# Split of the PSUM banks between the projection pool and the score pool, and the banks of the first MLP gate and up products

A Trainium2 kernel in raw Bass, reviewed for correctness before it was run.

## The reference

~~~python
import numpy as np
import jax
import jax.numpy as jnp
def _softmax(x, axis=-1):
    return jax.nn.softmax(x, axis=axis)
def _gelu(x):
    return jax.nn.gelu(x, approximate=True)
def _silu(x):
    return jax.nn.silu(x)
def _sigmoid(x):
    return jax.nn.sigmoid(x)
def _layernorm(x, axis=-1, eps=1e-05):
    m = jnp.mean(x, axis=axis, keepdims=True)
    v = jnp.var(x, axis=axis, keepdims=True)
    return (x - m) / jnp.sqrt(v + eps)
def _scatter_add(tgt, idx, src, axis=0):
    return tgt.at[idx].add(src)
def _segment_sum(src, seg, n):
    return jax.ops.segment_sum(src, seg, n)
kernel_name = 'mk_sandwich_d1_jaxref_r8_cf1b76'
def setup_inputs(seed: int=0):
    np.random.seed(seed)
    _w = jnp.asarray
    def _L0_attn_setup():
        import jax, jax.numpy as jnp
        import numpy as np
        BATCH, SEQ, D_MODEL, N_HEADS, D_HEAD = (2, 256, 256, 16, 128)
        ATTN_SCALE = np.sqrt(D_HEAD).astype(np.float32)
        IGNORE = jnp.float32(-100000.0)
        key = jax.random.key(seed)
        ks = jax.random.split(key, 5)
        init = 1.0 / np.sqrt(D_MODEL)
        return {'x': jax.random.normal(ks[0], (BATCH, SEQ, D_MODEL), jnp.float32), 'W_Q': jax.random.normal(ks[1], (N_HEADS, D_MODEL, D_HEAD), jnp.float32) * init, 'W_K': jax.random.normal(ks[2], (N_HEADS, D_MODEL, D_HEAD), jnp.float32) * init, 'W_V': jax.random.normal(ks[3], (N_HEADS, D_MODEL, D_HEAD), jnp.float32) * init, 'W_O': jax.random.normal(ks[4], (N_HEADS, D_HEAD, D_MODEL), jnp.float32) * init, 'b_Q': jnp.zeros((N_HEADS, D_HEAD), jnp.float32), 'b_K': jnp.zeros((N_HEADS, D_HEAD), jnp.float32), 'b_V': jnp.zeros((N_HEADS, D_HEAD), jnp.float32), 'b_O': jnp.zeros((D_MODEL,), jnp.float32)}
    _L0_attn_in = _L0_attn_setup()
    def _L0_ffn_setup():
        import jax, jax.numpy as jnp
        import numpy as np
        BLOCK_SIZE = 32
        HIDDEN_SIZE = 256
        MLP_DIM = 2048
        NVFP4_LUT = jnp.array([0.0, 0.5, 1.0, 1.5, 2.0, 3.0, 4.0, 6.0, 0.0, -0.5, -1.0, -1.5, -2.0, -3.0, -4.0, -6.0], dtype=jnp.float32)
        def dequant_nvfp4(W_packed, scales, block=BLOCK_SIZE):
            N = W_packed.shape[0]
            low = W_packed & 15
            high = W_packed >> 4 & 15
            idx = jnp.stack([low, high], axis=-1).reshape(N, -1)
            vals = NVFP4_LUT[idx]
            K = vals.shape[1]
            vals = vals.reshape(N, K // block, block) * scales[:, :, None]
            return vals.reshape(N, K)
        key = jax.random.key(seed)
        ks = jax.random.split(key, 7)
        x = jax.random.normal(ks[0], (4, 32, HIDDEN_SIZE), dtype=jnp.float32)
        gate_W_packed = jax.random.randint(ks[1], (MLP_DIM, HIDDEN_SIZE // 2), 0, 32, dtype=jnp.int32)
        gate_scales = jax.random.uniform(ks[2], (MLP_DIM, HIDDEN_SIZE // BLOCK_SIZE), dtype=jnp.float32) * 0.1 + 0.001
        up_W_packed = jax.random.randint(ks[3], (MLP_DIM, HIDDEN_SIZE // 2), 0, 32, dtype=jnp.int32)
        up_scales = jax.random.uniform(ks[4], (MLP_DIM, HIDDEN_SIZE // BLOCK_SIZE), dtype=jnp.float32) * 0.1 + 0.001
        down_W_packed = jax.random.randint(ks[5], (HIDDEN_SIZE, MLP_DIM // 2), 0, 32, dtype=jnp.int32)
        down_scales = jax.random.uniform(ks[6], (HIDDEN_SIZE, MLP_DIM // BLOCK_SIZE), dtype=jnp.float32) * 0.1 + 0.001
        return {'x': x, 'gate_W_packed': gate_W_packed, 'gate_scales': gate_scales, 'up_W_packed': up_W_packed, 'up_scales': up_scales, 'down_W_packed': down_W_packed, 'down_scales': down_scales}
    _L0_ffn_in = _L0_ffn_setup()
    _d = {'L0_attn_x': _L0_attn_in['x'], 'L0_attn_W_Q': _L0_attn_in['W_Q'], 'L0_attn_W_K': _L0_attn_in['W_K'], 'L0_attn_W_V': _L0_attn_in['W_V'], 'L0_attn_W_O': _L0_attn_in['W_O'], 'L0_attn_b_Q': _L0_attn_in['b_Q'], 'L0_attn_b_K': _L0_attn_in['b_K'], 'L0_attn_b_V': _L0_attn_in['b_V'], 'L0_attn_b_O': _L0_attn_in['b_O'], 'L0_ffn_gate_W_packed': _L0_ffn_in['gate_W_packed'], 'L0_ffn_gate_scales': _L0_ffn_in['gate_scales'], 'L0_ffn_up_W_packed': _L0_ffn_in['up_W_packed'], 'L0_ffn_up_scales': _L0_ffn_in['up_scales'], 'L0_ffn_down_W_packed': _L0_ffn_in['down_W_packed'], 'L0_ffn_down_scales': _L0_ffn_in['down_scales']}
    _x0 = _d['L0_attn_x']
    _d['L0_attn_x'] = jax.random.normal(jax.random.fold_in(jax.random.key(seed), 1), (16, 256, 256), dtype=_x0.dtype)
    del _x0
    return _d
def reference(L0_attn_x, L0_attn_W_Q, L0_attn_W_K, L0_attn_W_V, L0_attn_W_O, L0_attn_b_Q, L0_attn_b_K, L0_attn_b_V, L0_attn_b_O, L0_ffn_gate_W_packed, L0_ffn_gate_scales, L0_ffn_up_W_packed, L0_ffn_up_scales, L0_ffn_down_W_packed, L0_ffn_down_scales):
    def _L0_attn_ref(x, W_Q, W_K, W_V, W_O, b_Q, b_K, b_V, b_O):
        import jax, jax.numpy as jnp
        import numpy as np
        BATCH, SEQ, D_MODEL, N_HEADS, D_HEAD = (2, 256, 256, 16, 128)
        ATTN_SCALE = np.sqrt(D_HEAD).astype(np.float32)
        IGNORE = jnp.float32(-100000.0)
        q = jnp.einsum('bpd,hde->bphe', x, W_Q) + b_Q
        k = jnp.einsum('bpd,hde->bphe', x, W_K) + b_K
        v = jnp.einsum('bpd,hde->bphe', x, W_V) + b_V
        scores = jnp.einsum('bqhe,bkhe->bhqk', q, k) / ATTN_SCALE
        S = x.shape[1]
        causal = jnp.tril(jnp.ones((S, S), bool))
        scores = jnp.where(causal, scores, IGNORE)
        attn = jax.nn.softmax(scores, axis=-1)
        z = jnp.einsum('bkhe,bhqk->bqhe', v, attn)
        out = jnp.einsum('bqhe,hed->bqd', z, W_O) + b_O
        return out
    def _L0_ffn_ref(x, gate_W_packed, gate_scales, up_W_packed, up_scales, down_W_packed, down_scales):
        import jax, jax.numpy as jnp
        import numpy as np
        BLOCK_SIZE = 32
        HIDDEN_SIZE = 256
        MLP_DIM = 2048
        NVFP4_LUT = jnp.array([0.0, 0.5, 1.0, 1.5, 2.0, 3.0, 4.0, 6.0, 0.0, -0.5, -1.0, -1.5, -2.0, -3.0, -4.0, -6.0], dtype=jnp.float32)
        def dequant_nvfp4(W_packed, scales, block=BLOCK_SIZE):
            N = W_packed.shape[0]
            low = W_packed & 15
            high = W_packed >> 4 & 15
            idx = jnp.stack([low, high], axis=-1).reshape(N, -1)
            vals = NVFP4_LUT[idx]
            K = vals.shape[1]
            vals = vals.reshape(N, K // block, block) * scales[:, :, None]
            return vals.reshape(N, K)
        B, S, H = x.shape
        xt = x.reshape(B * S, H)
        Wg = dequant_nvfp4(gate_W_packed, gate_scales)
        Wu = dequant_nvfp4(up_W_packed, up_scales)
        Wd = dequant_nvfp4(down_W_packed, down_scales)
        gate = jnp.einsum('th,nh->tn', xt, Wg)
        up = jnp.einsum('th,nh->tn', xt, Wu)
        gelu = jnp.tanh(0.7978845608028654 * (gate + 0.044715 * gate ** 3)) * gate * 0.5 + gate * 0.5
        inter = gelu * up
        out = jnp.einsum('tn,hn->th', inter, Wd)
        return out.reshape(B, S, H)
    x = L0_attn_x
    x = x + _layernorm(_L0_attn_ref(_layernorm(x, axis=-1), L0_attn_W_Q, L0_attn_W_K, L0_attn_W_V, L0_attn_W_O, L0_attn_b_Q, L0_attn_b_K, L0_attn_b_V, L0_attn_b_O), axis=-1)
    x = x + _layernorm(_L0_ffn_ref(_layernorm(x, axis=-1), L0_ffn_gate_W_packed, L0_ffn_gate_scales, L0_ffn_up_W_packed, L0_ffn_up_scales, L0_ffn_down_W_packed, L0_ffn_down_scales), axis=-1)
    return x
_drawn_inputs = setup_inputs
def setup_inputs(seed=0):
    import zlib
    import numpy as np
    out = dict(_drawn_inputs(seed))
    spreads = {'L0_attn_b_Q': (0.0, 0.1),
     'L0_attn_b_K': (0.0, 0.1),
     'L0_attn_b_V': (0.0, 0.1),
     'L0_attn_b_O': (0.0, 0.1)}
    factors = {}
    for name, (base, spread) in spreads.items():
        noise = np.random.default_rng([zlib.crc32(name.encode()), seed]).standard_normal(out[name].shape)
        drawn = base * np.exp(spread * noise) if base else spread * noise
        out[name] = jnp.asarray(drawn.astype(out[name].dtype))
    for name, factor in factors.items():
        out[name] = (out[name] * factor).astype(out[name].dtype)
    return out
~~~

## The kernel before

This version passed the check below.

Parts that the change does not touch are left out, as marked.

~~~python
import concourse.bass as bass
from concourse import mybir
from contextlib import ExitStack
F32 = mybir.dt.float32
F32R = mybir.dt.float32r
I32 = mybir.dt.int32
F16 = mybir.dt.float16
ALU = mybir.AluOpType
ACT = mybir.ActivationFunctionType
P = 128
D = 256
KT = D // P
HEADS = 16
E = 128
SEQ = 256
CHUNK = 512
TT = CHUNK // P
TOKENS = 16 * SEQ
NCH = TOKENS // CHUNK
HG = 4
EPS = 1e-5
MASKED = -100000.0 * float(E) ** 0.5
SCALE = float(E) ** -0.5
MLP = 2048
NT = MLP // P
BLK = 32
PIECES = 3 * NT
GELU_C = 0.7978845608028654
GELU_A = 0.044715
def both(a, b, h):
    return (a, h), (b, h if a == "q" else h + 1)
PAIRS = [both("q", "k", 0), both("q", "k", 1), both("v", "v", 0), both("v", "v", 2),
         both("q", "k", 2), both("q", "k", 3)]
for h in range(0, HEADS - HG, HG):
    PAIRS += [both("o", "o", h), both("q", "k", h + 4), both("q", "k", h + 5), both("o", "o", h + 2),
              both("q", "k", h + 6), both("v", "v", h + 4), both("v", "v", h + 6),
              both("q", "k", h + 7)]
PAIRS += [both("o", "o", HEADS - HG), both("o", "o", HEADS - 2)]
FIRST_PAIRS = 6
def piece_of_step(n):
    c, j = n // HEADS, n % HEADS
    if c and j in W4_SLOTS:
        piece = (c - 1) * len(W4_SLOTS) + W4_SLOTS.index(j)
        return piece if piece < PIECES else None
    return None
def w4_place(unit):
    q, r = unit // 3, unit % 3
    return 4 * q + 2 * r if r < 2 else 2 * NT + 2 * q
def pairs_of_step(n):
    first = FIRST_PAIRS + 2 * n
    return range(first, min(first + 2, len(PAIRS)))
RAW = 2
FB, UB = 3, 3
W4_SLOTS = [1, 3, 5, 7, 9, 11, 13, 15]
X1_ROOTS, NEXT_ROOTS = 9, 13
class Tally:
    def __init__(self, sem, value=0):
        self.sem, self.value = sem, value
    def add(self, ins, by=1):
        ins.then_inc(self.sem, by)
        self.value += by
        return self.value
def split_count(kind, h):
    return 1 + [(kind, h) in pair for pair in PAIRS].index(True)
STEPS_ALL = NCH * HEADS
def step_plan(n):
    last = STEPS_ALL - 1
    if n == last:
        return [("gu", 0), ("T", n), ("out", n - 3), ("z", n - 2), ("pT", n - 1), ("gu", 1)]
    if n == last + 1:
        return [("out", n - 3), ("z", n - 2), ("pT", n - 1), ("gu", 2), ("out", n - 2),
                ("z", n - 1), ("gu", 3), ("out", n - 1)]
    values = [("v", t) for t in range(TT)]
    if n == 0:
        return [("q", 1), ("k", 1), ("scores", 0), *values[:2], ("T", 0), ("scores", 1)]
    if n == 1:
        return [("q", 2), ("k", 2), *values[2:], ("T", 1), ("pT", 0), ("scores", 2)]
    plan = [("q", n + 1), ("k", n + 1), ("T", n)]
    if n % HEADS == HEADS - 2:
        plan += [("xT", 0)]
    if n > 2:
        plan += [("out", n - 3)]
    if n % HEADS == HEADS - 2:
        plan += [("xT", 1)]
    if n > 1:
        plan += [("z", n - 2)]
    plan += [("pT", n - 1), ("scores", n + 1)]
    return plan + values if n % HG == 1 else plan
STEPS = [(n, kind, m) for n in range(STEPS_ALL + 1) for kind, m in step_plan(n)]
def vector_steps():
    for n in range(STEPS_ALL + 1):
        plan = step_plan(n)
        if n > 1 and ("scores", n + 1) in plan:
            plan.remove(("z", n - 2))
            plan.insert(plan.index(("scores", n + 1)) + 1, ("z", n - 2))
        yield from ((n, kind, m) for kind, m in plan)
FULLS = ("q", "k", "v", "z", "xT")
LAST_Z = ("z", STEPS_ALL - 1)
def whole(kind, m):
    return kind == "v" and m % 2 == 1
def full_key(n, kind, m):
    if kind == "xT":
        return (kind, n // HEADS + 1, m)
    if kind == "v":
        return (kind, n // HG, m)
    return (kind, m)
def full_places():
    place = {("xT", 0, 0): 0, ("xT", 0, 1): 1, ("q", 0): 2, ("k", 0): 3}
    gates, late, at = {}, [], len(place)
    for n, kind, m in STEPS:
        if kind == "gu" and m < 2:
            gates[m] = at
            at += 1
        elif kind in FULLS:
            key = full_key(n, kind, m)
            if kind == "z" and n == STEPS_ALL:
                at = place["z", m - 1] + FB
            if whole(kind, m):
                late.append(at)
            place[key] = at
            at += 1
    return place, gates, late
PLACE, GATES, LATE = full_places()
ORDER = {place: i for i, place in enumerate(sorted(PLACE.values()))}
SPLITS = {place: i for i, place in enumerate(sorted(set(PLACE.values()) - set(LATE)))}
COPIES = {place: i for i, place in enumerate(LATE)}
def bank_of(key):
    return PLACE[key] % FB
def nth(key):
    return ORDER[PLACE[key]] + 1
def split(key):
    return SPLITS[PLACE[key]] + 1
def copied(key):
    return COPIES[PLACE[key]] + 1
class Memory:
    def __init__(self, nc, ctx):
        def sb(name, shape, dt=F32):
            return ctx.enter_context(nc.sbuf_tensor(name, shape, dt))
        self.ident = sb("ident", [P, P])
        self.power = sb("power", [P, TT])
        self.stream = sb("stream", [P, TT, D])
        self.x_res = sb("x_res", [P, TT, D])
        self.xnT = [sb(f"xnT_{s}", [P, KT, CHUNK], F32R) for s in ("hi", "lo")]
        self.zT = [sb(f"zT_{s}", [P, CHUNK], F32R) for s in ("hi", "lo")]
        self.pT = [sb(f"pT_{s}", [P, 2, 2, P], F32R) for s in ("hi", "lo")]
        self.wqk_p = [sb(f"wqk_{s}", [P, HEADS, 2, KT, E], F32R) for s in ("hi", "lo")]
        self.wv_p = [sb(f"wv_{s}", [P, HEADS, KT, E], F32R) for s in ("hi", "lo")]
        self.wo_p = [sb(f"wo_{s}", [P, HEADS, D], F32R) for s in ("hi", "lo")]
        self.mask = sb("mask", [P, SEQ])
        self.raw = sb("w_raw", [P, RAW, 2, D])
        self.x_in = sb("x_in", [P, TT, D])
        self.qT = [[sb(f"qT{i}_{s}", [P, 2, P], F32R) for s in ("hi", "lo")] for i in range(2)]
        self.kT = [[sb(f"kT{i}_{s}", [P, CHUNK], F32R) for s in ("hi", "lo")] for i in range(2)]
        self.q_early = [sb(f"q_early{i}", [P, 2, P]) for i in range(2)]
        self.k_early = [sb(f"k_early{i}", [P, 2, P]) for i in range(2)]
        self.v = [sb(f"v_{s}", [P, TT // 2, HG * E], F32R) for s in ("hi", "lo")]
        self.v_late = sb("v_late", [P, TT // 2, HG * E])
        rows = sb("probs", [P, 2 * CHUNK])
        self.probs = [rows[:, b * 384:(b + 1) * 384] for b in range(2)]
        self.turned = sb("turned", [P, 4, 3, 2, 32])
        backs = sb("back", [P, 2, 4, 3, 2, 32])
        self.back = [backs[:, i] for i in range(2)]
        self.bias_q = sb("bias_q", [P, HEADS])
        self.bias_k = sb("bias_k", [P, HEADS])
        self.bias_v = sb("bias_v", [P, HEADS])
        self.bias_o = sb("bias_o", [P, 2])
        self.nmax = [[sb(f"nmax{i}{b}", [P, 2]) for b in range(2)] for i in range(2)]
        self.sums = [sb(f"sums{i}", [P, 4]) for i in range(2)]
        self.rsum = [sb(f"rsum{i}", [P, 4]) for i in range(2)]
        self.words = sb("words", [P, P], I32)
        self.spread = sb("spread", [P, P], I32)
        self.scale = sb("scale", [P, P])
        self.w4 = sb("w4", [P, 2, P])
        self.w4_hi = sb("w4_hi", [P, 2, P], F32R)
        self.stats = sb("stats", [P, TT, 6])
        self.mv = sb("mv", [P, TT, 2])
        self.var_eps = sb("var_eps", [P, TT])
        self.rstd = sb("rstd", [P, TT])
        raw = self.raw[:].rearrange("p a b d -> p (a b d)")
        self.th = [raw[:, i * CHUNK:(i + 1) * CHUNK] for i in range(2)]
        self.act_v = [rows[:, i * CHUNK:(i + 1) * CHUNK] for i in range(2)]
        self.iT = [*([p[:] for p in k] for k in self.kT), *([p[:, i, :] for p in self.v]
                                                            for i in range(2))]
        self.first_raw = [self.raw[:, 0], self.raw[:, 1],
                          *(self.x_res[:, 2 * i:2 * i + 2, :] for i in range(2)),
                          *(p[:].rearrange("p a u b j -> p (a u b j)")[:, 0:2 * D].rearrange(
                              "p (a d) -> p a d", a=2) for p in self.back)]
        self.given = self.stream[:].rearrange("p (h a) d -> p h (a d)", h=2)
        places = [raw, backs[:].rearrange("p n a u b j -> p (n a u b j)")[:, 0:TT * D]]
        self.given_turned = [v.rearrange("p (a t h j) -> p a t h j", t=TT, h=2, j=BLK)
                             for v in places]
        def blocks(view):
            return view.rearrange("p (k t r i) -> p k t r i", t=TT, r=KT, i=BLK)
        self.rows_turned = blocks(backs[:].rearrange("p n a u b j -> p (n a u b j)")[:, 0:TT * D])
        self.rows_back = blocks(self.x_in[:].rearrange("p t d -> p (t d)"))
        self.rows = [[[p[:, kt, :] for kt in range(KT)] for p in self.xnT],
                     [[p[:] for p in self.zT],
                      [p[:].rearrange("p u b q -> p (u b q)") for p in self.pT]]]
        def bank(name, shape):
            return ctx.enter_context(nc.psum_tensor(name, shape, F32))
        self.fbank = [bank(f"fbank{i}", [P, 512]) for i in range(FB)]
        self.ubank = [bank(f"ubank{i}", [P, 512]) for i in range(UB)]
        self.obank = [bank(f"obank{i}", [P, 2, D]) for i in range(2)]
        self.columns = [b[:].rearrange("p a d -> p (a d)") for b in self.obank]
        self.gbank = [*(self.fbank[GATES[i] % FB] for i in range(2)), self.fbank[bank_of(LAST_Z)]]
        self.hbank = [self.ubank[(2 * STEPS_ALL - UB + i) % UB] for i in range(3)]
    def w4_at(self, part, piece):
        if piece < 2 * HEADS:
            return self.wqk_p[part][:].rearrange("p h m k e -> p (h m) k e")[:, piece:]
        return self.wv_p[part][:, piece - 2 * HEADS:]
    def raw_of(self, n):
        return self.first_raw[n] if n < FIRST_PAIRS else self.raw[:, n % RAW]
    def parts_of(self, pair):
        (kind, h), _ = pair
        if kind == "q":
            return [p[:, h].rearrange("p m k e -> p m (k e)") for p in self.wqk_p]
        if kind == "v":
            return [p[:, h:h + 2].rearrange("p h k e -> p h (k e)") for p in self.wv_p]
        return [p[:, h:h + 2] for p in self.wo_p]
class Signals:
    def __init__(self, nc, ctx):
        def sem(name):
            return ctx.enter_context(nc.semaphore(name))
        self.first_w = [sem(f"first_w_loaded{i}") for i in range(FIRST_PAIRS)]
        self.w = [sem(f"w_loaded{i}") for i in range(RAW)]
        self.w_hi = sem("w_hi")
        self.w_split = sem("w_split")
        self.bias = sem("bias_loaded")
        self.const = sem("const_ready")
        self.words = sem("words_loaded")
        self.spread = sem("words_spread")
        self.w4 = sem("w4_dequantised")
        self.w4_hi = sem("w4_hi")
        self.w4_lo = sem("w4_lo")
        self.w4_stored = sem("w4_stored")
        self.w4_all = [sem(f"w4_loaded{q}") for q in range(NT // 2)]
        self.first_x = [sem(f"first_x_loaded{t}") for t in range(TT)]
        self.first_xn = sem("first_xn_ready")
        self.first_xT = sem("first_half_xT_ready")
        self.first_hi = sem("first_half_xT_hi")
        self.x = sem("x_loaded")
        self.xres = sem("x_res_loaded")
        self.res_used = sem("residual_added")
        self.stored = sem("x1_stored")
        self.given = sem("given_turned")
        self.given_sent = sem("turned_given_stored")
        self.given_back = sem("turned_given_back")
        self.var = sem("variance_ready")
        self.rstd = sem("rstd_ready")
        self.xn = sem("xn_ready")
        self.full = sem("full_ready")
        self.hi = sem("full_hi")
        self.lo = sem("full_lo")
        self.late = sem("v_late_copied")
        self.scores = sem("scores_ready")
        self.masked = sem("masked_ready")
        self.exp = sem("exp_ready")
        self.rsum = sem("sums_inverted")
        self.probs = sem("probs_ready")
        self.turned = sem("probs_turned")
        self.sent = sem("turned_stored")
        self.back = sem("turned_back")
        self.pT_hi = sem("pT_hi")
        self.pT_lo = sem("pT_lo")
        self.out = sem("out_ready")
        self.out_used = sem("out_evacuated")
        self.dve = sem("dve_chain")
        self.pool = sem("pool_chain")
        self.rows_turned = sem("rows_turned")
        self.rows_sent = sem("turned_rows_stored")
        self.rows_back = sem("turned_rows_back")
        self.rows_hi = sem("rows_hi")
        self.rows_lo = sem("rows_lo")
        self.gate = sem("gate_ready")
        self.up = sem("up_ready")
        self.sq = sem("square_ready")
        self.arg = sem("tanh_argument_ready")
        self.tanh = sem("tanh_ready")
        self.inter = sem("inter_ready")
        self.iT_hi = sem("inter_hi")
        self.iT_lo = sem("inter_lo")
        self.down = sem("down_ready")
        self.down_used = sem("down_evacuated")
        self.last_down = sem("last_down_ready")
        self.last_y = sem("last_y_ready")
        self.y = sem("y_ready")
        self.yres = sem("y_res_loaded")
        self.y_stored = sem("y_stored")
def x1_norm(c):
    return 2 * c + 2
def next_norm(c):
    return 2 * c + 3
def y_norm(c):
    return 2 * NCH + 2 * c + (2 if c < NCH else 1)
def y_next_norm(c):
    return 2 * NCH + 2 * c + 3
def mlp_plan(c, j):
    ahead = [("gu", j + 2)] if c < NCH - 1 or j + 2 < NT else []
    if c == 0 and j < 3:
        ahead = [("gu", 4)] if j == 0 else []
    if c == NCH - 1 and j >= NT - 4:
        ahead = [("gu", NT - 2), ("gu", NT - 1)] if j == NT - 4 else []
    if j == NT - 4 and c < NCH - 1:
        return ahead + [("rows", c + 1), ("down", j)]
    if j == NT - 2:
        return [("down", j)] + ahead
    return ahead + [("down", j)]
MLP_STEPS = [(c, j, kind, m) for c in range(NCH) for j in range(NT) for kind, m in mlp_plan(c, j)]
def slot(n):
    return n % 2 if n < 4 else (n - 2) % 3
def before_in_slot(n):
    return next((i for i in range(n - 1, -1, -1) if slot(i) == slot(n)), None)
def load_program(sp, mem, s, x_v, w_pairs, biases, words_v, scales_v, w4_v, x1_v, turned_v, given_v, rows_v,
                 out_v):
    half = TT // 2
    def chunk(view, c):
        return view[:, c * TT:(c + 1) * TT, :]
    def part_of(view, c, i):
        return view[:, c * TT + i * half:c * TT + (i + 1) * half, :]
    def load_w4(unit):
        q, r = unit // 3, unit % 3
        if r < 2:
            sp.wait_ge(s.full, nth(("k", (NCH - 1) * HEADS + 2 * q + r)))
        else:
            sp.wait_ge(s.full, nth(("v", (NCH - 1) * (HEADS // HG) + (2 * q + 1) // HG, TT - 1)))
        sp.wait_ge(s.w4_stored, 32 * PIECES)
        at = w4_place(unit)
        for part in range(2):
            sp.dma_start(mem.w4_at(part, at)[:, 0:2].bitcast(F32),
                         w4_v[part][:, 2 * unit:2 * unit + 2]).then_inc(s.w4_all[q], 16)
    def load_pair(n):
# ... lines 332 to 399 left out
    for n in pairs_of_step(0):
        load_pair(n)
    for n in range(STEPS_ALL):
        c, j = n // HEADS, n % HEADS
        send(n)
# ... lines 405 to 470 left out
def scalar_program(act, mem, s):
# ... lines 472 to 486 left out
    def exps(u, i, b):
        act.wait_ge(s.masked, u + 1)
        pr, nmax, sums = mem.probs[b], mem.nmax[i][b], mem.sums[i][:, 2 * b:2 * b + 2]
        act.activation(pr[:, 0:P], pr[:, 0:P], ACT.Exp, bias=nmax[:, 0:1],
# ... lines 491 to 516 left out
    for kt in range(KT):
        act.activation(mem.xnT[0][:, kt, 0:SEQ], mem.ubank[kt][:, 0:SEQ],
                       ACT.Copy).then_inc(s.first_hi, 1)
    weights_hi(1)
    for kt in range(KT):
        key = ("xT", 0, kt)
        full(nth(key), mem.xnT[0][:, kt, SEQ:], mem.fbank[bank_of(key)][:, 0:SEQ]).then_inc(s.hi, 1)
    for n in range(2, FIRST_PAIRS):
        weights_hi(n)
    act.wait_ge(s.bias, 80)
    queries(nth(("q", 0)), 0, mem.fbank[bank_of(("q", 0))][:], mem.bias_q[:, 0:1])
    keys(nth(("k", 0)), 0, mem.fbank[bank_of(("k", 0))][:], mem.bias_k[:, 0:1])
    for n, kind, m in STEPS:
        c, j, h = n // HEADS, n % HEADS, m % HEADS
        if kind in FULLS:
            key = full_key(n, kind, m)
            count, bank = nth(key), mem.fbank[bank_of(key)][:]
            if kind == "q":
                queries(count, h % 2, bank, mem.bias_q[:, h:h + 1])
# ... lines 536 to 584 left out
            inter_hi(n, m)
        elif m == NT - 1:
            act.wait_ge(s.y_stored, c * 16 + 16)
            act.wait_ge(s.down, c + 1)
            for i in range(2):
                ins = act.activation(mem.given[:, i], mem.columns[i], ACT.Copy)
            ins.then_inc(s.down_used, 1)
def tensor_program(nc, pe, mem, s):
    def three(out, a, b, start, stop, skip=False):
        nc.tensor.matmul(out, a[0], b[0], start=start, stop=False, skip_group_check=skip)
        nc.tensor.matmul(out, a[0], b[1], start=False, stop=False, skip_group_check=skip)
        return nc.tensor.matmul(out, a[1], b[0], start=False, stop=stop, skip_group_check=skip)
    def bank_free(place):
        before = place - FB
        if before in COPIES:
            pe.wait_ge(s.late, COPIES[before] + 1)
        elif before >= 0:
            pe.wait_ge(s.lo, SPLITS[before] + 1)
    def project(bank, h, which):
        for kt in range(KT):
            last = three(bank[:], [p[:, h, which, kt, :] for p in mem.wqk_p],
                         [p[:, kt, :] for p in mem.xnT], kt == 0, kt == KT - 1)
        last.then_inc(s.full, 1)
    def transpose_x(kt, bank):
        for t in range(TT):
            last = nc.tensor.transpose(bank[:, t * P:(t + 1) * P], mem.stream[:, t, kt:D:KT],
                                       mem.ident[:])
        return last
    def scores(u, i, b):
        bank, o = mem.ubank[u % UB], b * SEQ
        nc.tensor.matmul(bank[:, 0:P], mem.q_early[i][:, b, :], mem.k_early[i][:, b, :],
                         start=True, stop=True)
        three(bank[:, P:384], [p[:, b, :] for p in mem.qT[i]],
              [p[:, o:o + SEQ] for p in mem.kT[i]], True, True).then_inc(s.scores, 1)
    def gate_up(n):
        i = n % NT
        if n < NT and i % 2 == 0:
            pe.wait_ge(s.w4_all[i // 2], 96)
        for up, banks in ((0, mem.gbank), (1, mem.hbank)):
            for kt in range(KT):
                piece = w4_place(3 * (i // 2) + i % 2) + up
                last = three(banks[slot(n)][:], [mem.w4_at(p, piece)[:, 0, kt, :] for p in range(2)],
                             [p[kt] for p in mem.rows[n // NT % 2]], kt == 0, kt == KT - 1)
            last.then_inc(s.up if up else s.gate, 1)
    pe.wait_ge(s.const, 3)
    for t in range(TT):
        pe.wait_ge(s.first_xn, t + 1)
        for kt in range(KT):
            bank = mem.ubank[kt] if t < 2 else mem.fbank[bank_of(("xT", 0, kt))]
            last = nc.tensor.transpose(bank[:, t % 2 * P:(t % 2 + 1) * P],
                                       mem.stream[:, t, kt:D:KT], mem.ident[:])
            if t == TT - 1:
                last.then_inc(s.full, 1)
        if t == 1:
            last.then_inc(s.first_xT, 1)
    pe.wait_ge(s.lo, KT)
    pe.wait_ge(s.w_split, split_count("k", 0))
    for m, kind in enumerate("qk"):
        key = (kind, 0)
        bank_free(PLACE[key])
        project(mem.fbank[bank_of(key)], 0, m)
    for n, kind, m in STEPS:
        c, j, h = n // HEADS, n % HEADS, m % HEADS
        if kind in FULLS:
            key = full_key(n, kind, m)
            bank = mem.fbank[bank_of(key)]
            bank_free(PLACE[key])
        if kind in ("q", "k"):
            if kind == "q" and m < HEADS:
                pe.wait_ge(s.w_split, split_count("k", m))
            if kind == "q" and h == 0:
                pe.wait_ge(s.lo, split(("xT", m // HEADS, KT - 1)))
            project(bank, h, 0 if kind == "q" else 1)
        elif kind == "xT":
            if m == 0:
                pe.wait_ge(s.xn, c + 1)
            transpose_x(m, bank).then_inc(s.full, 1)
        elif kind == "v":
            first = j // HG * HG
            if m == 0 and c == 0:
                pe.wait_ge(s.w_split, split_count("v", first + HG - 1))
            for kt in range(KT):
                last = three(bank[:].rearrange("p (h e) -> p h e", h=HG),
                             [p[:, kt, m * P:(m + 1) * P] for p in mem.xnT],
                             [p[:, first:first + HG, kt, :] for p in mem.wv_p],
                             kt == 0, kt == KT - 1)
            last.then_inc(s.full, 1)
        elif kind == "scores":
            pe.wait_ge(s.lo, split(("k", m)))
            for b in range(2):
                u = 2 * m + b
                if u >= UB:
                    pe.wait_ge(s.masked, u - UB + 1)
                scores(u, h % 2, b)
        elif kind == "z":
            if m % HG == 0:
                pe.wait_ge(s.lo, split(("v", m // HG, TT - 2)))
                pe.wait_ge(s.late, copied(("v", m // HG, TT - 1)))
            e0 = (m % HG) * E
            pe.wait_ge(s.pT_lo, m + 1)
            for b in range(2):
                o = b * SEQ
                three(bank[:, o:o + SEQ].rearrange("p (u e) -> p u e", e=P),
                      [p[:, b, e0:e0 + E] for p in mem.v], [p[:, :, b, :] for p in mem.pT],
                      True, False)
                last = nc.tensor.matmul(bank[:, o + P:o + SEQ].rearrange("p (a j) -> p a j", j=32),
                                        mem.v_late[:, b, e0:e0 + E], mem.back[m % 2][:, :, 2, b, :],
                                        start=False, stop=True)
            last.then_inc(s.full, 1)
        elif kind == "out":
            pe.wait_ge(s.lo, split(("z", m)))
            if h == 0 and m:
                pe.wait_ge(s.out_used, m // HEADS)
            if m < HEADS:
                pe.wait_ge(s.w_split, split_count("o", m))
            for i in range(2):
                last = three(mem.columns[i], [p[:, h, i * P:(i + 1) * P] for p in mem.wo_p],
                             [p[:] for p in mem.zT], h == 0, h == HEADS - 1, skip=True)
            if h == HEADS - 1:
                last.then_inc(s.out, 1)
        elif kind == "gu":
            if m == 0:
                pe.wait_ge(s.lo, split(("xT", NCH, KT - 1)))
            if m < 2:
                bank_free(GATES[m])
                pe.wait_ge(s.masked, 2 * STEPS_ALL - 2 + m)
            else:
                pe.wait_ge(s.inter, before_in_slot(m) + 1)
            gate_up(m)
    for c, j, kind, m in MLP_STEPS:
        n = c * NT + m
        if kind == "gu":
            ahead = c * NT + m
            if ahead == 4:
                pe.wait_ge(s.lo, split(LAST_Z))
                pe.wait_ge(s.masked, 2 * STEPS_ALL)
            else:
                pe.wait_ge(s.inter, before_in_slot(ahead) + 1)
            if m == NT:
                pe.wait_ge(s.rows_lo, KT * (c + 1))
            gate_up(ahead)
        elif kind == "down":
            pe.wait_ge(s.iT_hi, n + 1)
            pe.wait_ge(s.iT_lo, n + 1)
            if m == 0:
                pe.wait_ge(s.out_used, NCH)
                if c:
                    pe.wait_ge(s.down_used, c)
            k = w4_place(3 * (m // 2) + 2)
            for i in range(2) if c < NCH - 1 else ():
                last = three(mem.columns[i], [mem.w4_at(p, k)[:, i, m % 2, :] for p in range(2)],
                             [p for p in mem.iT[m % 4]], m == 0, m == NT - 1, skip=True)
            for t in range(TT) if c == NCH - 1 else ():
                out = mem.obank[t // 2][:, t % 2, :].rearrange("p (h e) -> p h e", e=P)
                last = three(out, [p[:, t * P:(t + 1) * P] for p in mem.iT[m % 4]],
                             [mem.w4_at(p, k)[:, 0:2, m % 2, :] for p in range(2)],
                             m == 0 and t % 2 == 0, m == NT - 1, skip=True)
                if c == NCH - 1 and m == NT - 1 and t % 2:
                    last.then_inc(s.last_down, 1)
            if c < NCH - 1 and m == NT - 1:
                last.then_inc(s.down, 1)
def vector_program(dve, mem, s):
    chain = Tally(s.dve)
    xn, x_in, x_res = mem.stream, mem.x_in, mem.x_res
    def after(ins):
        chain.add(ins)
        dve.wait_ge(s.dve, chain.value)
    def full(n, dst, hi, bank, bias=None):
        dve.wait_ge(s.hi, n)
        if bias is None:
            ins = dve.tensor_tensor(dst, bank, hi.bitcast(F32), ALU.subtract)
        else:
            ins = dve.scalar_tensor_tensor(dst, bank, bias, hi.bitcast(F32), ALU.add, ALU.subtract)
        ins.then_inc(s.lo, 1)
    def queries(n, i, bank, bias):
        full(n, mem.qT[i][1][:], mem.qT[i][0][:],
             bank.rearrange("p (b r e) -> p b r e", r=2, e=P)[:, :, 1, :], bias)
    def mask_scores(u, i, b):
        bank, pr, nmax = mem.ubank[u % UB], mem.probs[b], mem.nmax[i][b]
        dve.wait_ge(s.scores, u + 1)
        if u >= 2:
            dve.wait_ge(s.turned, u - 1)
        for lo, hi, part, mask in ((0, P, 0, mem.mask[:, P:SEQ]), (P, 384, 1, mem.mask[:])):
            last = dve.tensor_tensor_reduce(
                out=pr[:, lo:hi], in0=bank[:, lo:hi], in1=mask, scale=-SCALE, scalar=3.0e38,
                op0=ALU.add, op1=ALU.min, accum_out=nmax[:, part:part + 1])
        last.then_inc(s.masked, 1)
    def invert_sums(n, i):
        for b in range(2):
            dve.wait_ge(s.exp, 2 * n + b + 1)
            dve.reciprocal(mem.rsum[i][:, 2 * b:2 * b + 2],
                           mem.sums[i][:, 2 * b:2 * b + 2]).then_inc(s.rsum, 1)
    def stats_of(src, t):
        for i in (t, t + 1):
            last = dve.bn_stats(mem.stats[:, i, :], src[:, i, :])
        after(last)
    def moments():
        for t in range(TT):
            last = dve.bn_aggr(mem.mv[:, t, :], mem.stats[:, t, :])
        last.then_inc(s.var, 1)
    def standardise(dst, src, t):
        for i in (t, t + 1):
            last = dve.tensor_scalar(dst[:, i, :], src[:, i, :], mem.mv[:, i, 0:1],
                                     mem.rstd[:, i:i + 1], ALU.subtract, ALU.mult)
        return last
    def turn_given(n, i):
        view = mem.given_turned[0 if n < NCH - 1 else 1]
        if i == 0 and n == 0:
            dve.wait_ge(s.w_split, len(PAIRS))
        dve.transpose(view[:, :, :, i, :].rearrange("p a t j -> p t a j"),
                      mem.given[:, i].rearrange("p (t a i) -> p t a i", t=TT, i=BLK)
                      ).then_inc(s.given, 1)
    def given_stats(n, t):
        dve.wait_ge(s.given_back, 64 * (n + 1))
        view = mem.given_turned[0 if n < NCH - 1 else 1]
        for i in (t, t + 1):
            last = dve.bn_stats(mem.stats[:, i, :], view[:, :, i].rearrange("p k h j -> p k (h j)"))
        after(last)
    def given_standard(n, t):
        view = mem.given_turned[0 if n < NCH - 1 else 1]
        for i in (t, t + 1):
            last = dve.tensor_scalar(mem.stream[:, i, :].rearrange("p (h k j) -> p h k j", h=2, j=BLK),
                                     view[:, :, i].rearrange("p k h j -> p h k j"),
                                     mem.mv[:, i, 0:1], mem.rstd[:, i:i + 1],
                                     ALU.subtract, ALU.mult)
        after(last)
    def finish_x1(part, c):
        if part in (-2, -1):
            dve.wait_ge(s.out_used, c)
            turn_given(c - 1, part + 2)
        elif part in (0, 1):
            given_stats(c - 1, 2 * part)
        elif part == 2:
            moments()
        elif part in (3, 4):
            dve.wait_ge(s.rstd, x1_norm(c))
            given_standard(c - 1, 2 * (part - 3))
        else:
            t = 2 * (part - 5)
            dve.wait_ge(s.xres, c * 32)
            dve.tensor_tensor(xn[:, t:t + 2, :], xn[:, t:t + 2, :], x_res[:, t:t + 2, :],
                              ALU.add).then_inc(s.res_used, 1)
    def norm_next_x(part, c):
        if part in (0, 1):
            dve.wait_ge(s.x, c * 32 + 32)
            stats_of(x_in, 2 * part)
        elif part == 2:
            moments()
        else:
            dve.wait_ge(s.rstd, next_norm(c))
            if c:
# ... lines 836 to 855 left out
    NEXT_AT = {(10, "sum"): (0,), (12, "sum"): (1, 2), (13, "end"): (3, 4)}
# ... lines 857 to 868 left out
    def gated(n, j):
# ... lines 870 to 873 left out
        dve.wait_ge(s.up, n + 1)
        dve.scalar_tensor_tensor(act_v, act_v, 0.5, mem.hbank[slot(n)][:],
                                 ALU.mult, ALU.mult).then_inc(s.inter, 1)
    def half_moments(i):
# ... lines 878 to 890 left out
    for kt in range(KT):
        dve.wait_ge(s.first_hi, kt + 1)
        dve.tensor_tensor(mem.xnT[1][:, kt, 0:SEQ], mem.ubank[kt][:, 0:SEQ],
                          mem.xnT[0][:, kt, 0:SEQ].bitcast(F32), ALU.subtract)
    for kt in range(KT):
        key = ("xT", 0, kt)
        full(split(key), mem.xnT[1][:, kt, SEQ:], mem.xnT[0][:, kt, SEQ:],
             mem.fbank[bank_of(key)][:, 0:SEQ])
    dve.wait_ge(s.bias, 80)
    queries(split(("q", 0)), 0, mem.fbank[bank_of(("q", 0))][:], mem.bias_q[:, 0:1])
    full(split(("k", 0)), mem.kT[0][1][:], mem.kT[0][0][:], mem.fbank[bank_of(("k", 0))][:],
         mem.bias_k[:, 0:1])
    dve.wait_ge(s.const, 3)
    for n, kind, m in vector_steps():
        c, j, h = n // HEADS, n % HEADS, m % HEADS
        if kind in FULLS:
            key = full_key(n, kind, m)
            if whole(kind, m):
                if m == TT - 1:
                    extra(c, j, "end")
                continue
            count, bank = split(key), mem.fbank[bank_of(key)][:]
            if kind == "q":
                queries(count, h % 2, bank, mem.bias_q[:, h:h + 1])
# ... lines 915 to 918 left out
            elif kind == "z":
                full(count, mem.zT[1][:], mem.zT[0][:], bank, mem.bias_v[:, h:h + 1])
                if n < STEPS_ALL - 1:
                    invert_sums(n + 1, (n + 1) % 2)
                    extra(c, j, "sum")
# ... lines 924 to 938 left out
        elif kind == "gu":
            argument(m, m)
            if m:
                if m > 1:
                    dve.wait_ge(s.iT_lo, m - 1)
                gated(m, m)
        elif kind == "out" and m == STEPS_ALL - 4:
            dve.wait_ge(s.turned, 2 * STEPS_ALL)
            gated(0, 0)
    y = mem.stream
# ... lines 949 to 1127 left out
def block_kernel(nc, x, w_pairs, bq, bk, bv, bo, words, scales, out):
    x_v = x.rearrange("b (t p) d -> p (b t) d", p=P)
    out_v = out.rearrange("b (t p) d -> p (b t) d", p=P)
    x1 = nc.dram_tensor("x1_scratch", (TOKENS, D), F32, kind="Internal").ap()
    x1_v = x1.rearrange("(t p) d -> p t d", p=P)
    w4_v = [nc.dram_tensor(f"w4_{s}_scratch", (P, PIECES, 2, P), F32, kind="Internal").ap()
            for s in ("hi", "lo")]
    turned_v = nc.dram_tensor("turned_scratch", (2, 4, 32, 4, 192), F32, kind="Internal").ap()
    given_v = nc.dram_tensor("given_scratch", (4, 32, 4, TT * 2 * BLK), F32, kind="Internal").ap()
    rows_v = nc.dram_tensor("rows_scratch", (4, 32, 4, TT * KT * BLK), F32, kind="Internal").ap()
# ... lines 1138 to 1156 left out
def kernel(**inputs):
# ... lines 1158 to 1184 left out
    for name, a in laid.items():
        a = _np.ascontiguousarray(a)
        arrays[f"in_{name}"] = a
        aps.append(nc.dram_tensor(f"in_{name}", a.shape, _mybir.dt.from_np(a.dtype),
                                  kind="ExternalInput").ap())
    out = nc.dram_tensor("out_0", (16, SEQ, D), _mybir.dt.float32, kind="ExternalOutput").ap()
# ... lines 1191 to 1194 left out
~~~

## The change

The change gives the projection, value, z and transpose results four rotating PSUM banks instead of three, so the tensor engine can run further ahead of the evacuations. Scores keep two banks, which is enough for the two halves of one head. The MLP's three "up" banks become one bank from the larger pool plus the two score banks. The first MLP step then waits for that pool bank to be free instead of for an early score bank.

~~~diff
--- before.py
+++ after.py
@@ -49,9 +49,9 @@
 def pairs_of_step(n):
     first = FIRST_PAIRS + 2 * n
     return range(first, min(first + 2, len(PAIRS)))
 RAW = 2
-FB, UB = 3, 3
+FB, UB = 4, 2
 W4_SLOTS = [1, 3, 5, 7, 9, 11, 13, 15]
 X1_ROOTS, NEXT_ROOTS = 9, 13
 class Tally:
     def __init__(self, sem, value=0):
@@ -120,8 +120,9 @@
             place[key] = at
             at += 1
     return place, gates, late
 PLACE, GATES, LATE = full_places()
+FIRST_UP = PLACE["k", STEPS_ALL - 1] + FB
 ORDER = {place: i for i, place in enumerate(sorted(PLACE.values()))}
 SPLITS = {place: i for i, place in enumerate(sorted(set(PLACE.values()) - set(LATE)))}
 COPIES = {place: i for i, place in enumerate(LATE)}
 def bank_of(key):
@@ -202,9 +203,9 @@
         self.ubank = [bank(f"ubank{i}", [P, 512]) for i in range(UB)]
         self.obank = [bank(f"obank{i}", [P, 2, D]) for i in range(2)]
         self.columns = [b[:].rearrange("p a d -> p (a d)") for b in self.obank]
         self.gbank = [*(self.fbank[GATES[i] % FB] for i in range(2)), self.fbank[bank_of(LAST_Z)]]
-        self.hbank = [self.ubank[(2 * STEPS_ALL - UB + i) % UB] for i in range(3)]
+        self.hbank = [self.fbank[FIRST_UP % FB], *self.ubank]
     def w4_at(self, part, piece):
         if piece < 2 * HEADS:
             return self.wqk_p[part][:].rearrange("p h m k e -> p (h m) k e")[:, piece:]
         return self.wv_p[part][:, piece - 2 * HEADS:]
@@ -706,9 +707,12 @@
             if m == 0:
                 pe.wait_ge(s.lo, split(("xT", NCH, KT - 1)))
             if m < 2:
                 bank_free(GATES[m])
-                pe.wait_ge(s.masked, 2 * STEPS_ALL - 2 + m)
+                if m == 0:
+                    bank_free(FIRST_UP)
+                else:
+                    pe.wait_ge(s.masked, 2 * STEPS_ALL - 1)
             else:
                 pe.wait_ge(s.inter, before_in_slot(m) + 1)
             gate_up(m)
     for c, j, kind, m in MLP_STEPS:
~~~

## The check

The check is the build for the chip, then a run in the instruction-level simulator with its race detector on. The run must end, and the outputs must be finite and agree with the reference within bounds. The ways it can end:

A. it passes
B. a data race: two accesses to the same memory (SBUF, PSUM or DRAM) that nothing orders, a PSUM bank conflict among them
C. a semaphore race: a wait that different increments can meet, or an increment or clear that is not ordered with a wait and can change what the wait sees
D. deadlock or hang: instructions wait on each other for ever, whether the build finds the cycle, the simulator stops, or the run times out
E. NaN or inf turns up in an output or on the way
F. wrong values: finite, but they differ from the reference by more than the check allows
G. a read of memory that was never written or still holds another tile's data, or an access out of bounds
H. the build refuses the kernel: no space, an operand or instruction that the hardware rules do not allow, or a check of the builder such as low-precision accumulation
I. the chip stops the program with an error

## The review, before the run

**Bank budget.** `FB, UB = 4, 2` plus two `obank` tensors makes eight 2 KiB banks, so the allocation fits.

**Places at the end of the attention.** `full_places` starts at 4, and steps 0 and 1 add four places each. Steps 2 to 125 add 3·124 for q, k and z. They add 4·31 for the values at `n % HG == 1`, and 2·7 for `xT`. That reaches 522.
- Step 126 (126 % 16 = 14) emits q127=522, k127=523, xT0=524, xT1=525, z124=526.
- Step 127 emits gu0=527, z125=528, gu1=529.
- In step 128, z126=532 and z127=536, through `place["z", m - 1] + FB`.

**Gate and up banks.**
- `gbank` is fbank[527%4=3], fbank[529%4=1], fbank[536%4=0].
- `FIRST_UP = PLACE["k", STEPS_ALL - 1] + FB` is 523+4 = 527, which is exactly `GATES[0]`.
- So `hbank[0]` is `fbank[3]`, the same tensor as `gbank[0]`.
- The pool bank left unused is fbank[2], last held by z124 at 526. The place that follows it in that bank is 530.

**Consequence in `gate_up(0)`.** The loop `for up, banks in ((0, mem.gbank), (1, mem.hbank))` writes the gate product into fbank[3] and increments `s.gate`. With no wait, it then starts the up product in the same bank with `start=True`.

The square and tanh-argument work on ScalarE and VectorE reads `gbank[slot(n)]`; the separate `s.gate` and `s.up` semaphores imply that this starts once `s.gate` is raised. Nothing orders those reads against the up matmuls. The only later guard, `pe.wait_ge(s.inter, before_in_slot(m) + 1)`, protects the next user of the slot, not this one.

This is an unordered PE write against a read of the same bytes, and also a same-bank conflict of the kind described in the Trainium skill's "PSUM — Partial Sum Buffer". Even with lucky timing, the gate values would be replaced by up values in slot 0, which serves n = 0, 2, 5, 8 and so on. The added `bank_free(FIRST_UP)` repeats the wait of `bank_free(GATES[0])` and cannot separate the two products.

**Score banks with UB = 2.** PE's scores m (u = 2m, 2m+1) wait for `masked` ≥ 2m−1 and 2m. Those masks belong to head m−1, which VectorE handles one step earlier. They need only the turned probabilities of head m−2. No cycle appears, including at step 0, where scores 1 needs only the masks of scores 0.

**Other up banks.**
- `hbank[1]` is ubank[0], last used by u = 254. The wait `masked` ≥ 2·128−1 = 255 covers it.
- `hbank[2]` is ubank[1], last used by u = 255. The wait for 256 before `ahead == 4` covers it.
- `gbank[2]` is covered by `split(LAST_Z)`.

**`bank_free` lookups with FB = 4.** gu0 looks back to 523, gu1 to 525, z125 to 524, z126 to 528 and z127 to 532. All are keys of `SPLITS`, so there is no build-time key error. The opening places 2 and 3 need no wait, because fbank[2] and fbank[3] are still untouched.

**Evacuation order.** `vector_steps` moves z after scores but before the values, so `s.lo` still counts in place order.

**SBUF reuse.** zT, v, qT and kT are ordered by PE program order and the `full` counts, neither of which depends on FB.

**Start-up.** `mem.ubank[kt]` needs two banks, and two exist.

**Numerics and shapes.** Nothing here changes, apart from the overwritten gate.

**Least trusted place.** `FIRST_UP`, and `hbank[0]` built from it.

Chances: A 3%, B 86%, C 1%, D 2%, E 1%, F 5%, G 1%, H 1%, I 0%.

Forecast: B.

## The result

The version failed with a data race.

~~~text
PsumBankConflict: PSUM bank conflict (core 0): Activation READ(fbank3) and the earlier PE WRITE(fbank3) both use PSUM bank 3, partitions 0-31, and nothing orders them: the earlier instruction is PE instruction #5156 and engine Activation is only synchronized with PE instructions through #5150. Two engines may not access one 2048-byte PSUM bank within the same 32-partition quadrant at the same time, reads included and whether or not their bytes overlap (here partitions 0-127 on PE and 0-127 on Activation): the bank is one single-ported RAM per partition and the hardware does not arbitrate. On trn2 the NEFF runs to completion and NRT reports TRAINIUM_NC_ERROR_TYPE_PSUM_COLLISION (NRT_EXEC_COMPLETED_WITH_ERR, code 1004), a colliding read can return corrupted data and a colliding Activation or DVE write is mostly dropped; measured for every pairing of a PE write, an Activation read or write and a DVE read or write in one block, clean across quadrants and across banks. Order the two with a semaphore wait, or put them on different banks. (neuron-cc's scheduler fences such pairs, in a pass concourse does not run; Tile serializes the accesses to each PSUM bank.)
Prior Instruction I-11801 :  PE Matmult out=[dt.float32@fbank3_set:[[512, 128], [1, 512]]] in=[dt.float32r@xnT_hi_set+512:[[1024, 128], [1, 512]], dt.float32r@wqk_lo_set+384:[[8192, 128], [1, 128]]] start_tensor_calc=False stop_tensor_calc=True tile_size=(128, 128) tile_position=(0, 0)  update:S[up_ready]++1
Current Instruction I-4527 : ACT Activation wait:S[gate_ready]>=1 out=[dt.float32@w_raw_set:[[1024, 128], [1, 512]]] in=[dt.float32@fbank3_set:[[512, 128], [1, 512]], 0, 1, 0] func=ActivationFunctionType.Square  update:S[square_ready]++1
~~~

## The repair

A later version passed the same check. Against the failing version:

~~~diff
--- before.py
+++ after.py
@@ -115,19 +115,19 @@
             key = full_key(n, kind, m)
             if kind == "z" and n == STEPS_ALL:
                 at = place["z", m - 1] + FB
             if whole(kind, m):
                 late.append(at)
             place[key] = at
             at += 1
     return place, gates, late
 PLACE, GATES, LATE = full_places()
-FIRST_UP = PLACE["k", STEPS_ALL - 1] + FB
+FIRST_UP = GATES[1] + 1
 ORDER = {place: i for i, place in enumerate(sorted(PLACE.values()))}
 SPLITS = {place: i for i, place in enumerate(sorted(set(PLACE.values()) - set(LATE)))}
 COPIES = {place: i for i, place in enumerate(LATE)}
 def bank_of(key):
     return PLACE[key] % FB
 def nth(key):
     return ORDER[PLACE[key]] + 1
 def split(key):
     return SPLITS[PLACE[key]] + 1
~~~

## Why

**The fault.** Two lines give the first gate product and the first up product the same PSUM bank. They are `FIRST_UP = PLACE["k", STEPS_ALL - 1] + FB` and `self.hbank = [self.fbank[FIRST_UP % FB], *self.ubank]`.

**The arithmetic.** `full_places` starts at 4.
- Steps 0 and 1 add 8, which gives 12.
- Steps 2 to 125 add 372 for q, k and z, 124 for the values and 14 for `xT`, which gives 522.
- Step 126 assigns q127=522, k127=523, xT0=524, xT1=525 and z124=526.
- Step 127 opens with `("gu", 0)`, so `GATES[0]` is 527. Then z125 is 528 and `GATES[1]` is 529.
- Step 128 sets z126=532 and z127=536.

`FIRST_UP` is 523+4 = 527, the next place in k127's bank. Exactly three places (524, 525, 526) lie between, so the first gate already owns 527. With `FB` = 4, both `gbank[0]` and `hbank[0]` are `fbank[3]`.

**The order of events.** `gate_up(0)` walks `for up, banks in ((0, mem.gbank), (1, mem.hbank))`. Each product is six matmuls: two `kt` trips of `three`. The last gate matmul increments `s.gate`, and the up matmuls follow with no wait between.

The message fits this to the instruction.
- Activation is synchronised through PE instruction #5150, and the conflicting write is #5156, six later.
- That matmul reads `wqk_lo_set+384`. Piece 1 starts at 256 and `kt` = 1 adds 128, so it is an up weight. It carries `up_ready` and is the last matmul of the up product.
- The Activation is a `Square` waiting only for `S[gate_ready]>=1`, so it belongs to n = 0, and it reads `fbank3`.

Nothing holds the up product back until that read has ended. The added `bank_free(FIRST_UP)` looks back to place 523, as `bank_free(GATES[0])` does, so it repeats a wait already made.

In the version before, `hbank` held three different score banks and `gbank` came from the other pool, so the two could not meet.

**The repair.** The only line changed is `FIRST_UP = GATES[1] + 1`, which is 530. That has two effects.
- `hbank[0]` becomes `fbank[2]`. The six banks are then `fbank[3]`, `fbank[1]`, `fbank[0]` for gates and `fbank[2]`, `ubank[0]`, `ubank[1]` for ups, all different.
- `bank_free(FIRST_UP)` now looks back to 526, z124. PE therefore waits on `s.lo` for VectorE's split of z124. VectorE's `full` first waits on `s.hi`, so that wait covers ScalarE's read as well.

After z124 the places are 527, 528, 529, 532 and 536, in banks 3, 0, 1, 0 and 0. No attention result returns to `fbank[2]`. This is a cure: the products are apart in memory, and the new tenant waits for the old one.

The lines kept from the change do not cause the race by themselves: `FB, UB = 4, 2`, which enters it through the old `FIRST_UP` formula, the score banks in `hbank`, and the `masked` wait for `m` = 1. The repaired version passes with all of them in place.

**Not settled.** The run stopped at the first conflict, so it does not show later conflicts in slot 0, which serves n = 0, 2, 5, 8 and so on. Nor does it show what values the output would have held.

## On a chip

Yes. The Trainium skill's "PSUM — Partial Sum Buffer" says a TensorE write and a ScalarE read of one bank and quadrant at the same time raise a collision error (status 1004) and that colliding reads mostly return wrong data. By the code, even without an overlap in time the up product, begun with `start=True`, replaces the gate values in `fbank[3]`, so a read that comes late gets the wrong operand; no chip run is shown.

## The review in hindsight

The review forecast B and named the line that the repair changes. The deciding step was to count places to the end of the attention and find that `FIRST_UP` is 523+4 = 527, "which is exactly `GATES[0]`". It then asked what separates the two products inside `gate_up(0)` and found no wait.

It also saw that the new `bank_free(FIRST_UP)` only repeats the wait of `bank_free(GATES[0])`. It named `fbank[2]`, last held by z124 with next place 530, as the unused bank; that is the place and bank the repair takes.

The readers of the gate bank are in lines left out. The review inferred their timing from the separate `s.gate` and `s.up` semaphores, and the `Square` waiting for `S[gate_ready]>=1` confirms it for the ScalarE reader; the VectorE reader does not appear in the message. No real flaw shows.

## What to carry to other kernels

When a change moves buffers between rotating PSUM pools, compute the actual bank index of every tenant at the seam between phases, and check that tensors alive together have different indices. A formula such as "the last place plus the pool size" names the next place in a bank, which another tenant may already hold. Check also that a new free-bank wait looks back to a different user than the wait beside it; if both resolve to the same count on the same semaphore, the second protects nothing that the first does not.
